# A change to a kernel

A Trainium2 kernel in raw Bass. Each change is traced through the code before it is run; then its result is given, and at the end why.

## The inputs

From the reference program:

~~~python
kernel_name = 'mk_decoder_preln_d1_seqx_r8_77fd4f'
~~~

The reference program's inputs, by name, type and shape:

~~~text
x: float32 [8, 128, 128]
ctx_1024: float32 [8, 128, 128]
mask_Bx1xSxS2_bk1: bool [8, 1, 128, 128]
L0_attn_Wq_w: float32 [128, 128]
L0_attn_Wq_b: float32 [128]
L0_attn_Wk_w: float32 [128, 128]
L0_attn_Wk_b: float32 [128]
L0_attn_Wv_w: float32 [128, 128]
L0_attn_Wv_b: float32 [128]
L0_attn_convq_w: float32 [128, 128, 3]
L0_attn_convq_b: float32 [128]
L0_attn_convk_w: float32 [128, 128, 3]
L0_attn_convk_b: float32 [128]
L0_attn_qproj_w: float32 [128, 256]
L0_attn_qproj_b: float32 [128]
L0_attn_kproj_w: float32 [128, 256]
L0_attn_kproj_b: float32 [128]
L0_attn_tau1_w: float32 [256, 1, 3]
L0_attn_tau1_b: float32 [256]
L0_attn_tau2_w: float32 [16, 256, 1]
L0_attn_tau2_b: float32 [16]
L0_attn_del1_w: float32 [256, 1, 3]
L0_attn_del1_b: float32 [256]
L0_attn_del2_w: float32 [16, 256, 1]
L0_attn_del2_b: float32 [16]
L0_attn_out_w: float32 [128, 128]
L0_attn_out_b: float32 [128]
L0_xattn_Wq: float32 [128, 128]
L0_xattn_bq: float32 [128]
L0_xattn_Wk: float32 [128, 128]
L0_xattn_bk: float32 [128]
L0_xattn_Wv: float32 [128, 128]
L0_xattn_bv: float32 [128]
L0_xattn_Wo: float32 [128, 128]
L0_xattn_bo: float32 [128]
L0_ffn_router_w: float32 [64, 128]
L0_ffn_e_bias: float32 [64]
L0_ffn_Wg: float32 [64, 128, 64]
L0_ffn_Wu: float32 [64, 128, 64]
L0_ffn_Wd: float32 [64, 64, 128]
L0_ffn_SWg: float32 [128, 128]
L0_ffn_SWu: float32 [128, 128]
L0_ffn_SWd: float32 [128, 128]
~~~

## The kernel

This version passes the check below. Parts that the changes do not touch are left out, as marked.

~~~python
from contextlib import ExitStack
import concourse.bass as bass
from concourse import mybir
F32 = mybir.dt.float32
F32R = mybir.dt.float32r
F16 = mybir.dt.float16
BF16 = mybir.dt.bfloat16
I32 = mybir.dt.int32
U8 = mybir.dt.uint8
ALU = mybir.AluOpType
ACT = mybir.ActivationFunctionType
AX = mybir.AxisListType
P = 128
B = 8
T = B * P
H, DK = 16, 8
G = 4
J = H // G
HALF = T // 2
E, I = 64, 64
PAIRS = E * I // P
GE = 8
# ... lines 23 to 26 left out
S_MAX = 2 * G
Q_PARTS, K_PARTS = (0, 1, 0), (0, 0, 1)
# ... lines 29 to 41 left out
PACK_A = dict(ident=P, cq=3 * P, qp1T=P, qp2T=P, cqb=1, qpb=1, ck=3 * P, kp1T=P, kp2T=P, ckb=1, kpb=1,
              wqT=P, wkT=P, tau1=6, tau1b=2, del1=6, del1b=2, tau2T=32, del2T=32, bq=1, bk=1, tau2b=1,
              wvT=P, bv=P, bo=P, del2b=H, woT=P)
FOLD_LAST = "kpb"
PACK_B = dict(wq=P, wk=P, wv=P, wo=P, bq=1, bk=1, bv=P, bo=P, routerT=E, e_bias=E)
def columns(pack):
    at, out = 0, {}
    for name, n in pack.items():
        out[name] = (at, at + n)
        at += n
    return out, at
def decoder_layer(nc, x, ctxT, mask, pack_a, pack_b, w3, rowsd, outT):
    cols_a, n_a = columns(PACK_A)
    cols_b, n_b = columns(PACK_B)
    with ExitStack() as ctx:
        def sb(name, shape, dt=F32):
            return ctx.enter_context(nc.sbuf_tensor(name, shape, dt))
        def sem(name):
            return ctx.enter_context(nc.semaphore(name))
        bank = [ctx.enter_context(nc.psum_tensor(f"bank{i}", [P, 512], F32)) for i in range(8)]
        split_rows = nc.dram_tensor("split_rows", (3, P, 3, T), F32, kind="Internal").ap()
        kept = cols_a["ident"][1]
        SPREAD = 2 * FIRST - 2
        pa = sb("pa", [P, n_a])
        pb = sb("pb", [P, n_b])
        A = lambda name: pa[:, cols_a[name][0]:cols_a[name][1]]
        Bw = lambda name: pb[:, cols_b[name][0]:cols_b[name][1]]
        ident = A("ident")
        ring = sb("ring", [P, RING, 3, P])
        xres = sb("xres", [P, B, P])
        xnT = sb("xnT", [P, B, P + 2])
        qin = sb("qin", [P, B, P + 2])
        kin = sb("kin", [P, B, P + 2])
        ctxs = sb("ctxs", [P, B, P])
        xn = sb("xn", [P, B, P])
        maskb = sb("maskb", [P, B, P], BF16)
        identb = sb("identb", [P, P], BF16)
        identr = sb("identr", [P, P], F32R)
        warm = sb("warm", [P, 1])
        stats = sb("stats", [P, B, 6])
# ... lines 82 to 88 stand in the diff
        edelta = sb("edelta", [P, B, H])
        qc = sb("qc", [P, B, P])
        kc = [qin[:, :, 1:1 + P], kin[:, :, 1:1 + P]]
        tauT = sb("tauT", [P, B, P])
        stack_sizes = (("spare", 22 * P), ("khl0", 2 * T), ("kst0", G * T), ("qhl", 2 * T), ("pick", 4 * G * P), ("kst1", G * T),
                       ("qst", G * T), ("kbd", 2 * G * J * P))
        stacks = sb("stacks", [P, sum(n for _, n in stack_sizes)], F32R)
        stack_at, begin = {}, 0
# ... lines 97 to 99 left out
        by_part = lambda name: stack_at[name].rearrange("p (a b t) -> p a b t", a=2, b=B)
        by_group = lambda name: stack_at[name].rearrange("p (g b t) -> p g b t", g=G, b=B)
        qhl = by_part("qhl")
        khl = [by_part("khl0"), sb("khl1", [P, 2, B, P], F32R)]
        pick = stack_at["pick"].rearrange("p (m g r) -> p m g r", m=4, g=G)
        qst = by_group("qst")
        kst = [by_group("kst0"), by_group("kst1")]
        kbd = stack_at["kbd"].rearrange("p (s g j t) -> p s g j t", s=2, g=G, j=J)
# ... lines 108 to 114 stand in the diff
        negmax = sb("negmax", [P, P], F32R)
        key_rows = sb("key_rows", [P, G])
        halves = sb("halves", [P, 1])
        on = sb("on", [P, H, DK])
        rec = sb("rec", [P, H])
        onT = sb("onT", [P, P])
        xhl = khl[1][:, :, :, :].rearrange("p a b t -> p a (b t)")
        flat_tau, flat_q = (t[:, :, :].rearrange("p b t -> p (b t)") for t in (tauT, qc))
        flat_k = kin[:, :, :].rearrange("p b t -> p (b t)")
        HB, HE = B // 2, B // 2 * E
# ... lines 125 to 128 left out
        low = sb("low", [P, GE, GE])
        top8 = edelta[:, 0:4, :].rearrange("p b h -> p (b h)").rearrange("p (b i) -> p b i", b=B)
        sel = pa[0:E, kept:kept + SPREAD * I].rearrange("p (e i) -> p e i", e=SPREAD)
        spread = conv[:, 2:4, :, :].rearrange("p a b t -> p (a b) t").rearrange("p (u b) t -> p u b t", u=ROWS)
# ... lines 133 to 138 left out
        sg = qin[:, :, 0:P]
        scaled = conv[:, 0, :, :]
# ... lines 141 to 145 left out
        ld_x, ld_f, ld_a, ld_b, ld_ctx, ld_mask = (sem(f"ld_{n}") for n in ("x", "f", "a", "b", "ctx", "mask"))
        ld_w = [sem(f"ld_w{i}") for i in range(RING)]
        dve_step = sem("dve_step")
        pool_step = sem("pool_step")
        warmed = sem("warmed")
        pads_ready = sem("pads_ready")
        xn_ready = sem("xn_ready")
        stats_ready = sem("stats_ready")
        bias_added = sem("bias_added")
        xT_done = sem("xT_done")
# ... lines 156 to 163 stand in the diff
        conv_done = sem("conv_done")
        gelu_done = sem("gelu_done")
        tau_done = sem("tau_done")
        tau_ready = sem("tau_ready")
        delta_done = sem("delta_done")
        delta_sum = sem("delta_sum")
        delta_ready = sem("delta_ready")
        q_done = sem("q_done")
        q_ready = sem("q_ready")
        k_done = sem("k_done")
# ... lines 174 to 190 left out
        rows_got = [{lo // 2: sem(f"rows_got{i}_{lo}") for lo in los} for i, los in enumerate(((4, 6), (4, 6), (0, 4)))]
        kbd_ready = [sem(f"kbd_ready{i}") for i in range(2)]
        picks_ready = sem("picks_ready")
# ... lines 194 to 196 left out
        const_ready = sem("const_ready")
# ... lines 198 to 214 left out
        rows_ready = sem("rows_ready")
# ... lines 216 to 234 left out
            def link(ins):
                ins.then_inc(step, 1)
                count[0] += 1
                eng.wait_ge(step, count[0])
            return link, count
        def normalise(eng, link, n, lo, hi, fused):
            v, y, a, vh = (nwt[:, i, lo:hi] for i in range(4))
            eng.wait_ge(stats_ready, B * n + hi)
            link(eng.tensor_scalar(v, mv[:, lo:hi, 1], EPS, None, ALU.add))
            link(eng.tensor_scalar(vh, v, -0.5, None, ALU.mult))
            link(eng.tensor_scalar(y.bitcast(I32), v.bitcast(I32), -0.5, RSQRT_MAGIC, ALU.mult, ALU.add))
            for _ in range(3):
                link(eng.tensor_tensor(a, vh, y, ALU.mult))
                link(eng.tensor_tensor(a, a, y, ALU.mult))
                if fused:
                    link(eng.scalar_tensor_tensor(out=y, in0=a, scalar=1.5, in1=y, op0=ALU.add, op1=ALU.mult))
                else:
                    link(eng.tensor_scalar(a, a, 1.5, None, ALU.add))
                    link(eng.tensor_tensor(y, y, a, ALU.mult))
            if n > 0:
                eng.wait_ge(xT_done, 2 * n - 1 + lo // 4)
            for b in range(lo, hi):
                eng.tensor_scalar(xn[:, b, :], xres[:, b, :], mv[:, b, 0:1], nwt[:, 1, b:b + 1],
                                  ALU.subtract, ALU.mult).then_inc(xn_ready, 1)
        def normalise_one(eng, link, n, b):
# ... lines 260 to 262 left out
            link(eng.tensor_scalar(v, mv[:, b, 1:2], EPS, None, ALU.add))
            eng.tensor_scalar(vh, mv[:, b, 1:2], EPS, -0.5, ALU.add, ALU.mult)
            link(eng.tensor_scalar(y.bitcast(I32), v.bitcast(I32), -0.5, RSQRT_MAGIC, ALU.mult, ALU.add))
            for _ in range(3):
                link(eng.tensor_scalar(a, vh, y, y, ALU.mult, ALU.mult))
                link(eng.tensor_scalar(y, a, 1.5, y, ALU.add, ALU.mult))
            eng.tensor_scalar(xn[:, b, :], xres[:, b, :], mv[:, b, 0:1], nwt[:, 1, b:b + 1],
                              ALU.subtract, ALU.mult).then_inc(xn_ready, 1)
        def add_bias(eng, bias, lo, hi, done):
            eng.wait_ge(xn_ready, done)
            eng.tensor_tensor(xres[:, lo:hi, :], xres[:, lo:hi, :],
                              bias.unsqueeze(1).broadcast_to([P, hi - lo, P]), ALU.add).then_inc(bias_added, 1)
# ... lines 275 to 289 left out
        def _(sp):
            sp.dma_start(xres[:, :, :], x.rearrange("(b p) d -> p b d", p=P)).then_inc(ld_x, 16)
            nf = cols_a[FOLD_LAST][1]
            sp.dma_start(pa[:, 0:nf], pack_a[:, 0:nf]).then_inc(ld_f, 16)
            sp.dma_start(pa[:, nf:n_a], pack_a[:, nf:n_a]).then_inc(ld_a, 16)
# ... lines 295 to 304 left out
            def put_rows(i, hl, first, parts):
                for m, a in enumerate(parts):
                    sp.dma_start(split_rows[i, :, m, P * first:T],
                                 hl[:, a, first:B, :].bitcast(F32).rearrange("p b t -> p (b t)")).then_inc(rows_put[i], 16)
            def get_rows(i, st, lo, hi, quarters):
                src = split_rows[i].rearrange("(g j d) m t -> j (d m) g t", g=G, j=J)
                for j in quarters:
                    sp.dma_start(st[32 * j + S_MAX:32 * j + 32, :, lo:hi, :].bitcast(F32).rearrange("p g b t -> p g (b t)"),
                                 src[j, :, :, P * lo:P * hi]).then_inc(rows_got[i][lo // 2], 16)
            def get_maxima(lo):
                for j in range(J):
                    sp.dma_start(kst[1][32 * j:32 * j + S_MAX, :, lo:lo + 4, :].bitcast(F32).rearrange("p g b t -> p g (b t)"),
                                 kst[0][32 * j:32 * j + S_MAX, :, 4:B, :].bitcast(F32).rearrange("p g b t -> p g (b t)"))\
                        .then_inc(maxima_got, 16)
            def move_rows(s):
# ... lines 320 to 330 left out
                if s == 6:
                    sp.wait_ge(khi_ready, 4)
                    sp.wait_ge(klo_ready, 4)
                    put_rows(2, khl[1], 0, K_PARTS)
# ... lines 335 to 344 left out
            put_rows(0, khl[0], 4, K_PARTS)
            sp.wait_ge(qhi_ready, 2)
            sp.wait_ge(qlo_ready, 2)
            put_rows(1, qhl, 4, Q_PARTS)
            sp.wait_ge(rows_ready, 3)
# ... lines 350 to 365 left out
            def coefficient_rows(n):
# ... lines 367 to 369 left out
                for r in range(2):
                    sp.dma_start(spread[I * r:I * r + I, n % ROWS, :, :].rearrange("p b t -> p (b t)"),
                                 rowsd[c, e0 + r:e0 + r + 1, :].broadcast_to([I, HALF])).then_inc(ld_c[n % ROWS], 16)
# ... lines 373 to 394 left out
        def _(pe):
            def half(t, c, shift=1):
                return t[:, 4 * c:4 * c + 4, shift:shift + P]
            def mm(out, lhsT, rhs, start=True, stop=True):
                return pe.matmul(out, lhsT, rhs, start=start, stop=stop)
            def turn_inputs(n, c, out):
                for b in range(4 * c, 4 * c + 4):
                    pe.wait_ge(xn_ready, B * n + b + 1)
                    last = pe.transpose(out[:, P * (b % 4):P * (b % 4) + P], xn[:, b, :], ident)
                last.then_inc(xT_done, 1)
            def stack(out, m, hl, c, g, signal):
# ... lines 406 to 444 stand in the diff
                for b in range(4 * c, 4 * c + 4):
                    last = mm(out[:, P * (b % 4):P * (b % 4) + P], xnT[:, b, 1:1 + P] if n == 0 else ctxs[:, b, :],
                              A("wvT") if n == 0 else Bw("wv"))
                last.then_inc(v_done, 1)
            pe.wait_ge(picks_ready, 1)
            pe.wait_ge(q_ready, 2)
            pe.wait_ge(khi_ready, 2)
# ... lines 452 to 468 left out
            def delta(lo, hi):
                pe.wait_ge(gelu_done, 6)
                for b in range(lo, hi):
                    for r in range(2):
                        last = mm(bank[7][:, H * b:H * b + H], gelu_of(r, b), pa[:, d0 + H * r:d0 + H * r + H],
                                  r == 0, r == 1)
                last.then_inc(delta_done, hi - lo)
# ... lines 476 to 481 left out
            def scores(s, g):
# ... lines 483 to 495 left out
                if n == 1:
                    pe.matmul(out[:, :].rearrange("p (g k) -> p g k", g=J), identb[:, :],
                              maskb[:, b, :].unsqueeze(1).broadcast_to([P, J, P]), start=True, stop=False)
                mm(out[:, :], qst[:, g, b, :], kbd[:, s % 2, g, :, :], n == 0, True).then_inc(scored, 1)
            def turn_max(s):
# ... lines 501 to 503 left out
                pe.matmul(bank[5][:, :], identr[:, :], qst[:, :, s % B, :], start=True, stop=False,
                          skip_group_check=True)
                pe.wait_ge(max_split, s + 1)
                pe.matmul(bank[5][:, :].rearrange("p (g t) -> p g t", g=G), negmax[:, :],
                          identr[:, :].unsqueeze(1).broadcast_to([P, G, P]), start=False, stop=True,
                          skip_group_check=True).then_inc(max_turned, 1)
            def scoresT(s, g):
# ... lines 511 to 517 left out
                if n == 1:
                    pe.matmul(out[:, :].rearrange("p (g q) -> p g q", g=J), maskb[:, b, :],
                              identb[:, :].unsqueeze(1).broadcast_to([P, J, P]), start=True, stop=False)
                mm(out[:, :], kst[n][:, g, b, :], qbd[:, s % 2, g, :, :], n == 0, True).then_inc(scoredT, 1)
            def pv(s, g):
# ... lines 523 to 526 left out
                for j in range(J):
                    last = mm(bank[4][32 * j:32 * j + DK + 1, P * g:P * g + P], vs[s // B][:, s % B, J * g + j, :],
                              probs[:, i % 8, j, :])
                last.then_inc(pv_done, 1)
            def turn_out(s):
                pe.wait_ge(o_copied, s + 1)
                wait(pe, residual, s)
                for g in range(G):
                    last = pe.transpose(bank[6][:, P * g:P * g + P], oT[:, g, :], ident)
                last.then_inc(o_turned, 1)
            def turn_on(s):
                pe.wait_ge(normed, s + 1)
                pe.transpose(bank[6][:, 0:P], on[:, :, :].rearrange("p h d -> p (h d)"), ident)\
                    .then_inc(on_turned, 1)
            def project(s):
                pe.wait_ge(on_copied, s + 1)
                mm(bank[6][:, P:2 * P], onT[:, :], A("woT") if s < B else Bw("wo")).then_inc(projected, 1)
            def second_inputs(c):
                pe.wait_ge(v_copied, 4)
                pe.wait_ge(qst_ready, G + 2 * c)
                turn_inputs(1, c, bank[7])
            def second_queries(c):
                pe.wait_ge(xT_copied, 3 + c)
                mm(bank[7][:, :], Bw("wq"), half(xnT, c)).then_inc(q_done, 1)
# ... lines 551 to 558 left out
            def router_scores(c, out):
                pe.wait_ge(x3T_ready, c + 1)
                for b in range(4 * c, 4 * c + 4):
                    last = mm(out[:, E * (b % 4):E * (b % 4) + E], xnT[:, b, 1:1 + P], pb[:, r0:r1])
                last.then_inc(logits_done, 1)
# ... lines 564 to 574 left out
            for s in range(STEPS + 1):
                now, ahead = s < STEPS, s + 1 < STEPS
                inputs, making = {6: 0, 10: 1}.get(s), {7: 0, 11: 1}.get(s)
                early = ahead and making is None
# ... lines 579 to 647 left out
                if s == STEPS - 2:
                    turn_inputs(2, 0, bank[7])
# ... lines 650 to 653 left out
            def accumulate_residual(b):
                pe.wait_ge(residual, B + b + 1)
                pe.matmul(bank[b // 4][:, P * (b % 4):P * (b % 4) + P], xres[:, b, :], ident,
                          start=(b % 4 == 0), stop=False, skip_group_check=True)
            def products(n, of=(0, 1)):
# ... lines 659 to 661 left out
                for m in of:
# ... lines 663 to 665 left out
                    mm(out[:, :], whi(pair)[:, m, :], xh, True, False)
                    mm(out[:, :], whi(pair)[:, m, :], xl, False, False)
                    mm(out[:, :], wlo(pair)[:, m, :], xh, False, True).then_inc(signal, 1)
            def turn_coefficients(c):
                pe.wait_ge(coef_ready, c + 1)
                for b in range(4):
                    last = pe.transpose(bank[6 - 5 * c][0:E, P * b:P * b + P], coef[:, b, :], ident)
                last.then_inc(rowsT_done, 1)
# ... lines 674 to 684 left out
            def down(n, cols):
                w, pair = n % 4, n % PER_HALF
                acc, stop = bank[n // PER_HALF][:, cols], pair == PER_HALF - 1
                pe.matmul(acc, whi(pair)[:, 2, :], hhi[:, w, cols], start=False, stop=False, skip_group_check=True)
                pe.matmul(acc, whi(pair)[:, 2, :], hlo[:, w, cols], start=False, stop=False, skip_group_check=True)
                pe.matmul(acc, wlo(pair)[:, 2, :], hhi[:, w, cols], start=False, stop=stop,
                          skip_group_check=True).then_inc(down_done, 1)
            def unit(n):
# ... lines 693 to 714 left out
                if 1 <= n < FIRST:
                    wait(pe, h_done, n - 1)
                    mm(bank[6 + p][:, :], sel[:, 2 * n - 2:2 * n, :].rearrange("p e i -> p (e i)"),
# ... lines 718 to 723 left out
                if n == 5:
                    turn_inputs(2, 1, bank[1])
# ... lines 726 to 731 left out
                pe.wait_ge(last_hlo, i + 1)
                down(UNITS - 1, slice(2 * P * i, 2 * P * i + 2 * P))
        @block.scalar
        def _(act):
            def half(t, c, shift=0):
                return t[:, 4 * c:4 * c + 4, shift:shift + P]
            def four(b):
                return bank[b][:, :].rearrange("p (b t) -> p b t", b=4)
# ... lines 740 to 762 stand in the diff
                act.wait_ge(k_stacked, G * (2 * n + c) + g + 1)
                act.activation(half(kst[n][:, g, :, :], c), four(b), ACT.Identity,
                               bias=key_rows[:, g:g + 1]).then_inc(kst_ready, 1)
            act.wait_ge(ld_a, 16)
            t0 = cols_a["tau2T"][0]
            act.activation(tau2r[:, :, :, :].rearrange("p r h d -> p (r h) d"),
# ... lines 769 to 782 stand in the diff
                    act.activation(gelu_half(r, b), conv[:, 2 + r, b:b + 4, :], ACT.Gelu).then_inc(gelu_done, 1)
            for c in range(2):
                act.wait_ge(tau_done, c + 1)
                act.activation(half(tauT, c), four(3 + c), ACT.Sigmoid, bias=A("tau2b")).then_inc(tau_ready, 1)
# ... lines 787 to 799 stand in the diff
                high_keys(1, c, 1 + c, Bw("bk"))
            for g in range(G):
                stacked_keys(0, 0, g, 7 - 7 * (g % 2))
            act.wait_ge(rows_ready, 3)
            act.wait_ge(kst_ready, G)
            for j in range(2):
                r = slice(32 * j, 32 * j + 32)
                last = act.activation(kbd[r, 0, :, j, :], kst[0][r, :, 0, :].bitcast(F32), ACT.Copy)
            last.then_inc(kbd_first_high, 1)
            act.activation(warm[:, :], xnT[:, 0, 0:1], ACT.Exp).then_inc(exp_loaded, 1)
            def delta_weights(c):
# ... lines 811 to 815 left out
                act.activation(d, d, ACT.Exp, scale=0.5, bias=halves[:, :]).then_inc(delta_ready, 1)
            def copy_o(s):
                act.wait_ge(pv_done, G * s + G)
                wait(act, o_turned, s)
                act.activation(oT[:, :, :].rearrange("p g t -> p (g t)"), bank[4][:, :], ACT.Copy)\
                    .then_inc(o_copied, 1)
            def copy_on(s):
                act.wait_ge(on_turned, s + 1)
                wait(act, projected, s)
                act.activation(onT[:, :], bank[6][:, 0:P], ACT.Copy).then_inc(on_copied, 1)
# ... lines 826 to 831 left out
            def queries_with_max(s):
                act.wait_ge(max_turned, s + 1)
                wait(act, scoredT, G * (s - 1))
                for j in range(J - 1 if s < B else 2):
                    r = slice(32 * j, 32 * j + 32)
                    last = act.activation(qbd[r, s % 2, :, j, :], bank[5][r, :].rearrange("p (g t) -> p g t", g=G),
                                          ACT.Copy)
                last.then_inc(qbd_high, 1)
            def expert_inputs(c, b):
                act.wait_ge(xT_done, 4 + c + 1)
                act.activation(half(xnT, c, 1), four(b), ACT.Copy).then_inc(x3T_ready, 1)
                act.activation(xhl[:, 0, HALF * c:HALF * c + HALF].rearrange("p (b t) -> p b t", b=4),
                               four(b), ACT.Copy).then_inc(xhi_ready, 1)
# ... lines 845 to 847 left out
            def high_weights(pair):
                act.wait_ge(ld_w[pair % RING], loaded(pair))
                act.activation(whi(pair), ring[:, pair % RING, :, :], ACT.Copy).then_inc(whi_ready, 1)
            def second_stacked(c, g):
                act.wait_ge(q_stacked, G * (1 + c) + g + 1)
                act.activation(half(qst[:, g, :, :], c), four(7), ACT.Copy).then_inc(qst_ready, 1)
            for s in range(STEPS + 1):
                inputs, making = {6: 0, 10: 1}.get(s), {7: 0, 11: 1}.get(s)
                if making is not None:
                    act.wait_ge(q_done, 3 + making)
                    act.activation(half(qhl[:, 0, :, :], making), four(7), ACT.Identity, bias=Bw("bq"))\
# ... lines 859 to 886 left out
            def unit(n):
                p = n % 2
                act.wait_ge(gate_done, n + 1)
                out = sg[:, 4 * p:4 * p + 4, :] if n < FIRST else four(2 + p)
                if n == UNITS - 1:
                    for i in (0, 2):
                        act.activation(sg[:, 4 * p + i:4 * p + i + 2, :], four(2 + p)[:, i:i + 2, :], ACT.Silu)\
                            .then_inc(silu_done, 1)
                else:
                    act.activation(out, four(2 + p), ACT.Silu).then_inc(silu_done, 1)
# ... lines 897 to 909 left out
                if n == PER_HALF + LAG + 1:
                    act.wait_ge(down_done, PER_HALF)
                    act.activation(outs[:, 0, :], bank[0][:, :], ACT.Copy).then_inc(out_copied, 1)
            def last_high_products():
                n = UNITS - 1
                act.wait_ge(down_done, n - 3)
                for i in (0, 2):
                    act.wait_ge(h_done, n + 1 + i // 2)
                    act.activation(hhi[:, n % 4, P * i:P * i + 2 * P].rearrange("p (b t) -> p b t", b=2),
                                   hx[n % 4][:, i:i + 2, :], ACT.Copy).then_inc(hhi_ready, 1)
            def copy_rows(c, b):
                act.wait_ge(rowsT_done, c + 1)
                act.activation(coef_rows[:, c, :], bank[b][0:E, :], ACT.Copy).then_inc(rowsT_copied, 1)
            def high_product(n):
                act.wait_ge(h_done, n + 1)
                wait(act, down_done, n - 3)
                act.activation(hhi[:, n % 4, :].rearrange("p (b t) -> p b t", b=4), hx[n % 4],
                               ACT.Copy).then_inc(hhi_ready, 1)
# ... lines 928 to 930 left out
            for i in range(2):
                act.wait_ge(down_done, UNITS + 1)
                act.activation(outs[:, 1, 2 * P * i:2 * P * i + 2 * P], bank[1][:, 2 * P * i:2 * P * i + 2 * P], ACT.Copy)\
                    .then_inc(out_copied, 1)
        @block.vector
        def _(dve):
# ... lines 937 to 940 left out
            def half(t, c, shift=0):
                return t[:, 4 * c:4 * c + 4, shift:shift + P]
            def four(b):
                return bank[b][:, :].rearrange("p (b t) -> p b t", b=4)
            dve.wait_ge(ld_x, 16)
            for b in range(B):
                dve.bn_stats(stats[:, b, :], xres[:, b, :]).then_inc(dve_step, 1)
            steps[0] += B
            dve.wait_ge(dve_step, steps[0])
            for b in range(B):
                dve.bn_aggr(mv[:, b, :], stats[:, b, :]).then_inc(stats_ready, 1)
            dve.wait_ge(ld_f, 16)
            dve.tensor_reduce(key_rows[:, :].unsqueeze(2).unsqueeze(3),
# ... lines 954 to 965 stand in the diff
                    dve.wait_ge(conv_part, 2 * n + r + 1)
                    y = conv[:, 2 * n + r, :, :]
                    link(dve.scalar_tensor_tensor(out=y, in0=xnT[:, :, 1:1 + P], scalar=pa[:, w0 + 1:w0 + 2],
                                                  in1=y, op0=ALU.mult, op1=ALU.add))
                    dve.scalar_tensor_tensor(out=y, in0=xnT[:, :, 2:2 + P], scalar=pa[:, w0 + 2:w0 + 3],
                                             in1=y, op0=ALU.mult, op1=ALU.add).then_inc(conv_done, 1)
            dve.wait_ge(ld_a, 16)
# ... lines 973 to 985 stand in the diff
            def values(n, c, bias, b0):
                dve.wait_ge(v_done, 2 * n + (c + 1 if n else 2 - c))
                for b in range(4 * c, 4 * c + 4):
                    last = dve.tensor_tensor(
                        vs[n][:, b, :, 0:DK],
                        bank[b0][:, P * (b % 4):P * (b % 4) + P].rearrange("p (h d) -> p h d", h=H),
                        bias.rearrange("p (h d) -> p h d", h=H), ALU.add)
                last.then_inc(v_copied, 1)
            for c in range(2):
                dve.wait_ge(q_done, c + 1)
                dve.wait_ge(tau_ready, c + 1)
                dve.scalar_tensor_tensor(out=half(qc, c), in0=four(5 + c), scalar=foldb[:, 0:1], in1=half(tauT, c),
                                         op0=ALU.add, op1=ALU.mult).then_inc(q_ready, 1)
            def low_queries(n, c):
                dve.wait_ge(qhi_ready, 2 * n + c + 1)
                dve.tensor_tensor(half(qhl[:, 1, :, :], c), half(qc, c), half(qhl[:, 0, :, :], c).bitcast(F32),
                                  ALU.subtract).then_inc(qlo_ready, 1)
            def low_keys(n, c, b, bias):
                dve.wait_ge(khi_ready, 2 * n + c + 1)
# ... lines 1005 to 1015 stand in the diff
                dve.wait_ge(q_stacked, g + 1)
                dve.tensor_copy(half(qst[:, g, :, :], 0), four(5 + g % 2)).then_inc(qst_ready, 1)
            dve.wait_ge(kst_ready, G)
            for j in range(2, J):
                r = slice(32 * j, 32 * j + 32)
                last = dve.tensor_copy(kbd[r, 0, :, j, :], kst[0][r, :, 0, :].bitcast(F32))
            last.then_inc(kbd_first, 1)
            low_keys(1, 1, 2, Bw("bk"))
            def maximum(s, g):
                i = G * s + g
                dve.wait_ge(scored, i + 1)
                dve.tensor_reduce(rawmax[:, s % 2, g, :].unsqueeze(2), bank[i % 2][:, :].rearrange("p (j k) -> p j k", j=J),
                                  AX.X, ALU.max, negate=True).then_inc(maxed, 1)
            def split_max(s):
# ... lines 1030 to 1032 left out
                link(dve.tensor_copy(cols[:, :, :, 0:1], rawmax[:, s % 2, :, :].unsqueeze(3)))
                dve.tensor_tensor(cols[:, :, :, 1:2], rawmax[:, s % 2, :, :].unsqueeze(3),
                                  cols[:, :, :, 0:1].bitcast(F32), ALU.subtract).then_inc(max_split, 1)
            def queries_with_max(s):
                dve.wait_ge(max_turned, s + 1)
                wait(dve, scoredT, G * (s - 1))
                for j in range(J - 1 if s < B else 2, J):
                    r = slice(32 * j, 32 * j + 32)
                    last = dve.tensor_copy(qbd[r, s % 2, :, j, :], bank[5][r, :].rearrange("p (g t) -> p g t", g=G))
                last.then_inc(qbd_ready, 1)
            def norm(s):
                dve.wait_ge(o_turned, s + 1)
                o = bank[6][:, :].rearrange("p (h c) -> p h c", h=H)
                link(dve.reciprocal(rec[:, :].unsqueeze(2), o[:, :, DK:DK + 1]))
                wait(dve, on_turned, s)
                dve.tensor_tensor(on[:, :, :], o[:, :, 0:DK], rec[:, :].unsqueeze(2).broadcast_to([P, H, DK]),
                                  ALU.mult).then_inc(normed, 1)
            def add_residual(s):
# ... lines 1051 to 1053 left out
                dve.tensor_tensor(xres[:, b, :], xres[:, b, :], bank[6][:, P:2 * P], ALU.add).then_inc(residual, 1)
# ... lines 1055 to 1060 left out
            def router_space(*spaces):
# ... lines 1062 to 1067 left out
                biased = scratch(HE)
# ... lines 1069 to 1071 left out
                return biased, a4, b4, rounds, gs, rank, wsum
# ... lines 1073 to 1075 left out
            def first_sigmoids():
                dve.wait_ge(scores_ready, 1)
                link(dve.tensor_scalar(sc[:, 0:HB, :], sc[:, 0:HB, :], 1.0, None, ALU.add))
                link(dve.reciprocal(sc[:, 0:HB, :], sc[:, 0:HB, :]))
            def score_with_bias(c):
                dve.wait_ge(scores_ready, c + 1)
                link(dve.tensor_tensor(router[c][0].rearrange("p (b e) -> p b e", b=HB), sc[:, 0:HB, :],
                                       Bw("e_bias").unsqueeze(1).broadcast_to([P, HB, E]), ALU.add))
# ... lines 1084 to 1167 left out
            def coefficients(c):
                wsum = router[0][6] if c == 0 else second_sum
                dve.scalar_tensor_tensor(out=coef[:, :, :], in0=coef[:, :, :], scalar=ROUTE_SCALE,
                                         in1=wsum.unsqueeze(2).broadcast_to([P, HB, E]), op0=ALU.mult,
                                         op1=ALU.mult).then_inc(coef_ready, 1)
# ... lines 1173 to 1175 left out
            low_s, at = cells(bank[7], HE, 4)
            low_a, at = cells(bank[7], at, 2)
            low_b, at = cells(bank[7], at, 2)
            second_equal = bank[6][:, 0:HE].rearrange("p (b g f) -> p b g f", b=HB, g=GE)
            least, at = cells(bank[6], HE, 2)
            high_p, at = cells(bank[6], at, 1)
            next_p, at = cells(bank[6], at, 1)
            least_p, at = cells(bank[6], at, 1)
            top_p, at = cells(bank[6], at, 1)
            sums_p, at = cells(bank[6], at, 1)
            second_sum = bank[6][:, at:at + HB]
            high_s, at = cells(flat_k, 0, 4)
            high_a, at = cells(flat_k, at, 2)
            high_b, at = cells(flat_k, at, 2)
            greatest, at = cells(flat_k, at, 2)
            high_k, at = cells(flat_k, at, 1)
            next_k, at = cells(flat_k, at, 1)
            greatest_k, at = cells(flat_k, at, 1)
            next_top, at = cells(flat_k, at, 1)
            sums_k, at = cells(flat_k, at, 1)
            second_rank = flat_k[:, at:at + NG]
            def second_bias():
                dve.wait_ge(scores_ready, 2)
                for lo, out in ((0, low_s), (4, high_s)):
                    eighths = second_scores.rearrange("p (b g e) -> p b g e", b=HB, g=GE)[:, :, :, lo:lo + 4]
                    bias = Bw("e_bias").rearrange("p (g e) -> p g e", g=GE)[:, :, lo:lo + 4]
# ... lines 1202 to 1246 left out
            def second_stacked(c, g):
                dve.wait_ge(q_stacked, G * (1 + c) + g + 1)
                dve.tensor_copy(half(qst[:, g, :, :], c), four(5)).then_inc(qst_odd, 1)
            dve.wait_ge(rows_ready, 3)
            dve.wait_ge(ones_ready, 2)
            def delta_bias(c):
                dve.wait_ge(delta_done, 4 * c + 4)
                dve.tensor_tensor(edelta[:, 4 * c:4 * c + 4, :],
                                  bank[7][:, 4 * H * c:4 * H * c + 4 * H].rearrange("p (b h) -> p b h", b=4),
                                  A("del2b").unsqueeze(1).broadcast_to([P, 4, H]), ALU.add).then_inc(delta_sum, 1)
# ... lines 1257 to 1260 left out
            for s in range(STEPS + 1):
                ahead = s + 1 < STEPS
                early = ahead and s not in (7, 11)
# ... lines 1264 to 1270 left out
                    dve.scalar_tensor_tensor(out=half(qhl[:, 1, :, :], c), in0=four(7), scalar=Bw("bq"),
                                             in1=half(qhl[:, 0, :, :], c).bitcast(F32), op0=ALU.add,
                                             op1=ALU.subtract).then_inc(qlo_ready, 1)
# ... lines 1274 to 1315 left out
            def early_product(n):
# ... lines 1317 to 1319 left out
                dve.tensor_tensor(hx[n], sg[:, 4 * p:4 * p + 4, :], four(4 + p), ALU.mult).then_inc(gate_scaled, 1)
# ... lines 1321 to 1323 left out
            def early_coefficients(n):
                dve.wait_ge(gate_scaled, n + 1)
                dve.wait_ge(coefb_done, n)
                dve.tensor_tensor(hx[n], hx[n], four(6 + n % 2), ALU.mult).then_inc(h_done, 1)
# ... lines 1328 to 1338 left out
            def scale_gate(n):
                p = n % 2
                gate, out = four(2 + p), scaled[:, 4 * p:4 * p + 4, :]
# ... lines 1342 to 1344 left out
                else:
                    dve.wait_ge(ld_c[n % ROWS], spread_in(n))
                    dve.tensor_tensor(out, gate, spread[:, n % ROWS, :, :], ALU.mult).then_inc(gate_scaled, 1)
            def unit(n):
# ... lines 1349 to 1353 left out
                dve.tensor_tensor(hx[n % 4], scaled[:, 4 * p:4 * p + 4, :], four(4 + p), ALU.mult).then_inc(h_done, 1)
            def last_unit():
# ... lines 1356 to 1360 left out
                for i in (0, 2):
                    two = slice(4 * p + i, 4 * p + i + 2)
                    dve.wait_ge(silu_done, n + 1 + i // 2)
                    dve.tensor_tensor(scaled[:, two, :], sg[:, two, :], spread[:, n % ROWS, i:i + 2, :],
                                      ALU.mult).then_inc(gate_scaled, 1)
                    dve.wait_ge(gate_scaled, n + 1 + i // 2)
                    dve.tensor_tensor(hx[w][:, i:i + 2, :], scaled[:, two, :], four(4 + p)[:, i:i + 2, :],
                                      ALU.mult).then_inc(h_done, 1)
# ... lines 1369 to 1408 left out
                if n == 24:
                    take_eight(1)
                if n == 25:
                    keep_scores(1)
                if n == 26:
                    sum_scores(1)
                if n == 27:
                    coefficients(1)
# ... lines 1417 to 1425 stand in the diff
            pool.memset(negmax[:, :].bitcast(F32), 0.0).then_inc(ones_ready, 1)
            pool.memset(low[:, :, :], 0.0).then_inc(ones_ready, 1)
            pool.wait_ge(ones_ready, 3)
# ... lines 1429 to 1435 stand in the diff
            pool.wait_ge(kbd_first, 1)
            add_bias(pool, A("bo"), 0, B, B)
            pool.wait_ge(ld_mask, 16)
            pool.wait_ge(max_split, 1)
            pool.tensor_scalar(maskb[:, :, :], masku[:, :, :], MASKED, None, ALU.mult).then_inc(mask_ready, 1)
            pool.wait_ge(mask_ready, 1)
            pool.wait_ge(k_done, 2)
            pool.wait_ge(tau_done, 2)
# ... lines 1444 to 1446 left out
            for c in range(2):
# ... lines 1448 to 1450 left out
                pool.tensor_tensor(v0, v0, edelta[:, 4 * c:4 * c + 4, :].rearrange("p b h -> p (b h)").unsqueeze(2)
                                   .broadcast_to([P, 4 * H, DK + 1]), ALU.mult).then_inc(values_scaled, 1)
# ... lines 1453 to 1455 left out
            pool.tensor_copy(sel[:, :, :], ident[0:E, 0:SPREAD].unsqueeze(2).broadcast_to([E, SPREAD, I])).then_inc(sel_ready, 1)
# ... lines 1457 to 1461 left out
            def low_inputs(c):
                pool.wait_ge(xhi_ready, c + 1)
                pool.wait_ge(x3T_ready, c + 1)
                pool.tensor_tensor(xhl[:, 1, HALF * c:HALF * c + HALF].rearrange("p (b t) -> p b t", b=4),
                                   xnT[:, 4 * c:4 * c + 4, 1:1 + P],
# ... lines 1467 to 1510 left out
def kernel(**inputs):
# ... lines 1512 to 1519 left out
    row = lambda v: np.broadcast_to(v.reshape(1, -1), (P, v.size))
    taps = lambda w: w.transpose(0, 2, 1).reshape(P, 3 * P)
    second = lambda w: w.reshape(H, P, 2).transpose(1, 2, 0).reshape(P, 2 * H)
    part_a = dict(
        ident=np.eye(P, dtype=np.float32),
        ones_rows=col(np.float32(np.arange(P) % 32 < 2)), wqT=att("Wq_w").T, wkT=att("Wk_w").T, wvT=att("Wv_w").T,
        cq=taps(att("convq_w")), ck=taps(att("convk_w")),
        qp1T=att("qproj_w")[:, :P].T, qp2T=att("qproj_w")[:, P:].T,
        kp1T=att("kproj_w")[:, :P].T, kp2T=att("kproj_w")[:, P:].T,
        tau1=att("tau1_w").reshape(P, 6), tau1b=att("tau1_b").reshape(P, 2),
        del1=att("del1_w").reshape(P, 6), del1b=att("del1_b").reshape(P, 2),
        tau2T=second(att("tau2_w")), del2T=second(att("del2_w")),
        bq=col(att("Wq_b")), bk=col(att("Wk_b")), cqb=col(att("convq_b")), ckb=col(att("convk_b")),
        qpb=col(att("qproj_b")), kpb=col(att("kproj_b")),
        tau2b=col(np.broadcast_to(att("tau2_b").reshape(H, 1), (H, DK))),
        woT=att("out_w").T, bv=row(att("Wv_b")), bo=row(att("out_b")), del2b=row(att("del2_b")))
    part_b = dict(wq=xat("Wq"), wk=xat("Wk"), wv=xat("Wv"), wo=xat("Wo"), bq=col(xat("bq")), bk=col(xat("bk")),
# ... lines 1537 to 1556 left out
~~~

## The check

Each version is built for the chip and then run in the instruction-level simulator with its race detector on. The run must end, and the outputs must be finite and agree with the reference within bounds. A version can fail by a data race, a semaphore race, a deadlock, NaN or inf, wrong values, a read of memory that it has not written, or a refusal by the build. The simulator fills memory that was never written with NaN and refuses most reads of bytes that still belong to an earlier tile.

## Change 1, to the kernel above

~~~diff
--- before.py
+++ after.py
@@ -82,7 +82,10 @@
         mv = sb("mv", [P, B, 2])
         nwt = sb("nwt", [P, 4, B])
         oT = sb("oT", [P, G, P])
-        foldq = oT[:, 0:3, :]
+        convq = oT[:, 0:3, :]
+        folds = [t[:, :, :].rearrange("p b t -> p (b t)")[:, 0:3 * P].rearrange("p (k o) -> p k o", k=3) for t in (qin, kin)]
+        natural = qin[:, :, :].rearrange("p b t -> p (b t)")[:, 4 * P:6 * P].rearrange("p (n i) -> p n i", n=2)
+        negbias = sb("negbias", [P, 2])
         foldb = sb("foldb", [P, 2])
         conv = sb("conv", [P, 4, B, P])
         probs = conv[:, :, :, :].rearrange("p a b t -> p (a b t)").rearrange("p (i j t) -> p i j t", i=8, j=J)
@@ -108,7 +111,7 @@
         qbd = sb("qbd", [P, 2, G, J, P], F32R)
         vs = [sb(f"vs{n}", [P, B, H, DK + 1]) for n in range(2)]
         early = vs[1][:, :, :, :].rearrange("p b h d -> p (b h d)")
-        foldk = early[:, 0:3 * P].rearrange("p (k o) -> p k o", k=3)
+        convk = early[:, 0:3 * P].rearrange("p (k o) -> p k o", k=3)
         tau2r = early[:, 3 * P:5 * P].rearrange("p (r h d) -> p r h d", r=2, h=H)
         masku = early[:, 5 * P:7 * P].bitcast(U8).rearrange("p (b t) -> p b t", b=B)
         rawmax = sb("rawmax", [P, 2, G, J])
@@ -156,8 +159,13 @@
         xT_copied = sem("xT_copied")
         folded = sem("folded")
         fold_copied = sem("fold_copied")
-        in_done = sem("in_done")
-        in_copied = sem("in_copied")
+        natural_done = sem("natural_done")
+        natural_copied = sem("natural_copied")
+        composed = sem("composed")
+        compose_copied = sem("compose_copied")
+        bias_summed = sem("bias_summed")
+        bias_folded = sem("bias_folded")
+        bias_negated = sem("bias_negated")
         v_done = sem("v_done")
         v_copied = sem("v_copied")
         conv_part = sem("conv_part")
@@ -406,39 +414,63 @@
                 mm(out[:, :], pick[:, m, g, :], hl[:, 0, 4 * c:4 * c + 4, :], True, False)
                 mm(out[:, :], pick[:, m + 1, g, :], hl[:, 1, 4 * c:4 * c + 4, :], False, True).then_inc(signal, 1)
             pe.wait_ge(ld_f, 16)
-            for n, (conv_w, proj, bias) in enumerate((("cq", "qp2T", "cqb"), ("ck", "kp2T", "ckb"))):
+            def fold(n, conv_w, proj, added):
                 for k in range(3):
                     c0 = cols_a[conv_w][0] + P * k
-                    mm(bank[2 + n][:, P * k:P * k + P], pa[:, c0:c0 + P], A(proj))
-                mm(bank[4][:, n:n + 1], A(proj), A(bias)).then_inc(folded, 1)
+                    last = mm(bank[2 + n][:, P * k:P * k + P], pa[:, c0:c0 + P], A(proj), True, k != 1)
+                    if k == 1:
+                        last = mm(bank[2 + n][:, P:2 * P], ident, A(added), False, True)
+                last.then_inc(folded, 1)
+            def compose(n):
+                pe.wait_ge(fold_copied, n + 1)
+                mm(bank[5 + n][:, 0:3 * P], natural[:, n, :], folds[n][:, :, :].rearrange("p k o -> p (k o)"))\
+                    .then_inc(composed, 1)
+            def sum_bias(n, proj, conv_bias, bias):
+                mm(bank[4][:, n:n + 1], A(proj), A(conv_bias), True, False)
+                for k in range(3):
+                    last = mm(bank[4][:, n:n + 1], folds[n][:, k, :], A(bias), False, k == 2)
+                last.then_inc(bias_summed, 1)
+            def convolve(n, weights, c, out):
+                for k in range(3):
+                    mm(out[:, :], weights[:, k, :], half(xnT, c, k), k == 0, False)
+                edges = out[:, :].rearrange("p (b t) -> p b t", b=4)
+                for k, t in ((0, 0), (2, P - 1)):
+                    last = pe.matmul(edges[:, :, t:t + 1], folds[n][:, k, :],
+                                     negbias[:, n:n + 1].unsqueeze(2).broadcast_to([P, 4, 1]), start=False, stop=k == 2,
+                                     skip_group_check=True)
+                return last
+            fold(0, "cq", "qp2T", "qp1T")
+            pe.wait_ge(ld_a, 16)
+            for n, w in enumerate(("wqT", "wkT")):
+                last = pe.transpose(bank[0][:, P * n:P * n + P], A(w), ident)
+            last.then_inc(natural_done, 1)
+            fold(1, "ck", "kp2T", "kp1T")
+            pe.wait_ge(natural_copied, 1)
+            compose(0)
+            sum_bias(0, "qp2T", "cqb", "bq")
+            turn_inputs(0, 0, bank[0])
+            compose(1)
+            sum_bias(1, "kp2T", "ckb", "bk")
+            turn_inputs(0, 1, bank[1])
+            pe.wait_ge(pads_ready, 2)
+            pe.wait_ge(bias_negated, 1)
+            pe.wait_ge(bias_folded, 2)
             for c in range(2):
-                turn_inputs(0, c, bank[c])
-            pe.wait_ge(ld_a, 16)
+                pe.wait_ge(xT_copied, c + 1)
+                pe.wait_ge(compose_copied, c + 1)
+                convolve(0, convq, c, bank[5 + c]).then_inc(q_done, 1)
+            def time_scales():
+                pe.wait_ge(gelu_done, 2)
+                pe.wait_ge(const_ready, 1)
+                for c in range(2):
+                    for r in range(2):
+                        last = mm(bank[3 + c][:, :], tau2r[:, r, :, :], conv[:, r, 4 * c:4 * c + 4, :], r == 0, r == 1)
+                    last.then_inc(tau_done, 1)
+            convolve(1, convk, 0, bank[7]).then_inc(k_done, 1)
+            time_scales()
+            convolve(1, convk, 1, bank[0]).then_inc(k_done, 1)
             pe.wait_ge(ld_ctx, 16)
             pe.wait_ge(ld_b, 16)
-            pe.wait_ge(pads_ready, 6)
-            for c in range(2):
-                pe.wait_ge(xT_copied, c + 1)
-                mm(bank[5 + c][:, :], A("wqT"), half(xnT, c)).then_inc(in_done, 1)
-            for c in range(2):
-                mm(bank[7 - 7 * c][:, :], A("wkT"), half(xnT, c)).then_inc(in_done, 1)
-            pe.wait_ge(fold_copied, 4)
-            pe.wait_ge(in_copied, 2)
-            for c in range(2):
-                for k in range(3):
-                    last = mm(bank[5 + c][:, :], foldq[:, k, :], half(qin, c, k), k == 0, k == 2)
-                last.then_inc(q_done, 1)
-            pe.wait_ge(gelu_done, 2)
-            pe.wait_ge(const_ready, 1)
-            for c in range(2):
-                for r in range(2):
-                    last = mm(bank[3 + c][:, :], tau2r[:, r, :, :], conv[:, r, 4 * c:4 * c + 4, :], r == 0, r == 1)
-                last.then_inc(tau_done, 1)
-            pe.wait_ge(in_copied, 4)
-            for c in range(2):
-                for k in range(3):
-                    last = mm(bank[7 - 7 * c][:, :], foldk[:, k, :], half(kin, c, k), k == 0, k == 2)
-                last.then_inc(k_done, 1)
             for c in range(2):
                 mm(bank[1 + c][:, :], Bw("wk"), ctxs[:, 4 * c:4 * c + 4, :]).then_inc(k2_done, 1)
             def values(n, c, out):
@@ -740,23 +772,35 @@
             def copy_inputs(n, c, b):
                 act.wait_ge(xT_done, 2 * n + c + 1)
                 act.activation(half(xnT, c, 1), four(b), ACT.Copy).then_inc(xT_copied, 1)
-            act.wait_ge(pads_ready, 6)
+            act.wait_ge(pads_ready, 2)
             act.activation(warm[:, :], xnT[:, 0, 0:1], ACT.Gelu).then_inc(warmed, 1)
             act.wait_ge(keys_ready, 1)
-            for g in range(G):
+            def fill_keys(g):
                 act.activation(kst[0][:, g, 4:B, :].rearrange("p b t -> p (b t)"),
                                xnT[:, 0, 0:1].broadcast_to([P, HALF]), ACT.Identity,
                                bias=key_rows[:, g:g + 1]).then_inc(kst_filled, 1)
+            def copy_fold(n):
+                act.wait_ge(folded, n + 1)
+                act.activation(folds[n][:, :, :].rearrange("p k o -> p (k o)"), bank[2 + n][:, 0:3 * P], ACT.Copy)\
+                    .then_inc(fold_copied, 1)
+            def copy_composed(n, dst):
+                act.wait_ge(composed, n + 1)
+                act.activation(dst[:, :, :].rearrange("p k o -> p (k o)"), bank[5 + n][:, 0:3 * P], ACT.Copy)\
+                    .then_inc(compose_copied, 1)
+            fill_keys(0)
+            copy_fold(0)
+            act.wait_ge(natural_done, 1)
+            act.activation(natural[:, :, :].rearrange("p n i -> p (n i)"), bank[0][:, 0:2 * P], ACT.Copy)\
+                .then_inc(natural_copied, 1)
+            copy_fold(1)
+            copy_composed(0, convq)
             copy_inputs(0, 0, 0)
+            copy_composed(1, convk)
             copy_inputs(0, 1, 1)
             def first_tap(n, r, w, bias):
                 w0, b0 = cols_a[w][0] + 3 * r, cols_a[bias][0] + r
                 act.activation(conv[:, 2 * n + r, :, :], xnT[:, :, 0:P], ACT.Identity,
                                bias=pa[:, b0:b0 + 1], scale=pa[:, w0:w0 + 1]).then_inc(conv_part, 1)
-            def biased(dst, n, bias, banks):
-                for c in range(2):
-                    act.wait_ge(in_done, 2 * n + c + 1)
-                    act.activation(half(dst, c, 1), four(banks[c]), ACT.Identity, bias=A(bias)).then_inc(in_copied, 1)
             def high_keys(n, c, b, bias):
                 act.activation(half(khl[n][:, 0, :, :], c), four(b), ACT.Identity, bias=bias).then_inc(khi_ready, 1)
             def stacked_keys(n, c, g, b=7):
@@ -769,14 +813,15 @@
                            pa[:, t0:t0 + 2 * H].unsqueeze(2).broadcast_to([P, 2 * H, DK]), ACT.Copy).then_inc(const_ready, 1)
             act.wait_ge(xT_copied, 2)
             first_tap(0, 0, "tau1", "tau1b")
-            biased(qin, 0, "bq", (5, 6))
             first_tap(0, 1, "tau1", "tau1b")
+            fill_keys(1)
+            fill_keys(2)
             first_tap(1, 0, "del1", "del1b")
-            biased(kin, 1, "bk", (7, 0))
-            first_tap(1, 1, "del1", "del1b")
             for r in range(2):
                 act.wait_ge(conv_done, r + 1)
                 act.activation(conv[:, r, :, :], conv[:, r, :, :], ACT.Gelu).then_inc(gelu_done, 1)
+            first_tap(1, 1, "del1", "del1b")
+            fill_keys(3)
             for r in range(2):
                 act.wait_ge(conv_done, 3 + r)
                 for b in (0, 4):
@@ -787,13 +832,13 @@
             def high_queries(c):
                 act.wait_ge(q_ready, c + 1)
                 act.activation(half(qhl[:, 0, :, :], c), half(qc, c), ACT.Copy).then_inc(qhi_ready, 1)
+            act.wait_ge(bias_folded, 2)
+            high_queries(0)
+            high_queries(1)
             act.wait_ge(k_done, 1)
-            act.wait_ge(fold_copied, 4)
             high_keys(0, 0, 7, foldb[:, 1:2])
-            high_queries(0)
             act.wait_ge(k_done, 2)
             high_keys(0, 1, 0, foldb[:, 1:2])
-            high_queries(1)
             act.wait_ge(ld_b, 16)
             for c in range(2):
                 act.wait_ge(k2_done, c + 1)
@@ -954,12 +999,20 @@
                               ident.rearrange("p (j m c) -> p m j c", j=J, c=2)[:, 0:G, :, :], AX.XY, ALU.add)\
                 .then_inc(keys_ready, 1)
             normalise(dve, link, 0, 0, B, True)
-            for n, (dst, proj) in enumerate(((foldq, "qp1T"), (foldk, "kp1T"))):
-                dve.wait_ge(folded, n + 1)
-                link(dve.tensor_copy(dst[:, :, :].rearrange("p k o -> p (k o)"), bank[2 + n][:, 0:3 * P]))
-                dve.tensor_tensor(dst[:, 1, :], dst[:, 1, :], A(proj), ALU.add).then_inc(fold_copied, 1)
+            dve.wait_ge(ld_a, 16)
+            for n, bias in enumerate(("bq", "bk")):
+                last = dve.tensor_scalar(negbias[:, n:n + 1], A(bias), -1.0, None, ALU.mult)
+            last.then_inc(bias_negated, 1)
+            for at in range(3):
+                for m in (Q_PARTS[at], 2 + K_PARTS[at]):
+                    rows = pick[:, m, :, :].rearrange("p g r -> p (g r)").rearrange("p (h r) -> p h r", h=H)
+                    dve.wait_ge(rows_ready, 2)
+                    last = dve.tensor_copy(rows[:, :, S_MAX:32].rearrange("p h (d a) -> p h a d", a=3)[:, :, at, :],
+                                           ident.rearrange("p (h d) -> p h d", h=H))
+            last.then_inc(picks_ready, 1)
             for n, bias in enumerate(("qpb", "kpb")):
-                dve.tensor_tensor(foldb[:, n:n + 1], bank[4][:, n:n + 1], A(bias), ALU.add).then_inc(fold_copied, 1)
+                dve.wait_ge(bias_summed, n + 1)
+                dve.tensor_tensor(foldb[:, n:n + 1], bank[4][:, n:n + 1], A(bias), ALU.add).then_inc(bias_folded, 1)
             def later_taps(n, w):
                 for r in range(2):
                     w0 = cols_a[w][0] + 3 * r
@@ -973,13 +1026,6 @@
             dve.wait_ge(xT_copied, 2)
             later_taps(0, "tau1")
             later_taps(1, "del1")
-            for at in range(3):
-                for m in (Q_PARTS[at], 2 + K_PARTS[at]):
-                    rows = pick[:, m, :, :].rearrange("p g r -> p (g r)").rearrange("p (h r) -> p h r", h=H)
-                    dve.wait_ge(rows_ready, 3)
-                    last = dve.tensor_copy(rows[:, :, S_MAX:32].rearrange("p h (d a) -> p h a d", a=3)[:, :, at, :],
-                                           ident.rearrange("p (h d) -> p h d", h=H))
-            last.then_inc(picks_ready, 1)
             dve.tensor_copy(identb[:, :], ident).then_inc(dve_step, 1)
             dve.tensor_copy(identr[:, :], ident).then_inc(dve_step, 1)
             steps[0] += 2
@@ -1005,11 +1051,10 @@
                 dve.scalar_tensor_tensor(out=half(khl[n][:, 1, :, :], c), in0=four(b), scalar=bias,
                                          in1=half(khl[n][:, 0, :, :], c).bitcast(F32), op0=ALU.add,
                                          op1=ALU.subtract).then_inc(klo_ready, 1)
-            dve.wait_ge(fold_copied, 4)
+            low_queries(0, 0)
             low_keys(0, 0, 7, foldb[:, 1:2])
-            low_queries(0, 0)
+            low_queries(0, 1)
             low_keys(0, 1, 0, foldb[:, 1:2])
-            low_queries(0, 1)
             dve.wait_ge(ld_b, 16)
             low_keys(1, 0, 1, Bw("bk"))
             for g in range(G):
@@ -1417,9 +1462,8 @@
             last_unit()
         @block.gpsimd
         def _(pool):
-            for t in (xnT, qin, kin):
-                pool.memset(t[:, :, 0:1], 0.0).then_inc(pads_ready, 1)
-                pool.memset(t[:, :, P + 1:P + 2], 0.0).then_inc(pads_ready, 1)
+            pool.memset(xnT[:, :, 0:1], 0.0).then_inc(pads_ready, 1)
+            pool.memset(xnT[:, :, P + 1:P + 2], 0.0).then_inc(pads_ready, 1)
             pool.memset(kbd[:, :, :, :, :].bitcast(F32), 0.0).then_inc(rows_ready, 1)
             pool.memset(pick[:, :, :, :].bitcast(F32), 0.0).then_inc(rows_ready, 1)
             pool.memset(vs[0][:, :, :, DK:DK + 1], 1.0).then_inc(ones_ready, 1)
@@ -1429,7 +1473,7 @@
             for g in range(1, GE):
                 pool.memset(low[:, g, 0:g], 1.0).then_inc(ones_ready, 1)
             pool.memset(halves[:, :], 0.5).then_inc(halves_ready, 1)
-            pool.wait_ge(fold_copied, 4)
+            pool.wait_ge(xn_ready, B)
             pool.memset(qbd[:, :, :, :, :].bitcast(F32), 0.0).then_inc(rows_ready, 1)
             pool.memset(qst[:, :, 4:B, :].bitcast(F32), 0.0).then_inc(qst_cleared, 1)
             pool.wait_ge(ld_a, 16)
~~~

### Trace

1. Hunks in order.
- Tensors: `convq` takes `oT[:, 0:3, :]`; `folds` lies in flat `qin`/`kin` columns 0 to 383; `natural` lies in flat `qin` 512 to 767; `negbias` is new. `convk` takes `foldk`'s place in `vs[1]`.
- Semaphores: `in_done`/`in_copied` go; natural, composed, bias_summed, bias_folded and bias_negated come.
- PE: `fold`, `compose`, `sum_bias`, `convolve` over banks 0 and 2 to 7; the input projections go.
- ACT: copies of folds, natural and composed weights; `fill_keys` split; `high_queries` moved.
- DVE: `negbias`, the pick loop moved with `rows_ready` 2, `foldb` gated by `bias_summed`; low queries and keys reordered.
- Pool: pads only for `xnT`; `wait_ge(xn_ready, B)` replaces `fold_copied` 4.

2. Is the algebra kept? `folds[k]` is lhsT, [mid, out]. `natural` is the transpose of `wqT`, [mid, in], so `natural.T @ folds` is [in, out], the right lhsT for `half(xnT, c, k)`. The bias sums tap k times `bq` for all three taps plus qp2·cqb. At t=0 tap 0 sees a pad, at t=127 tap 2 does; `((0, 0), (2, P - 1))` with `negbias` takes those two terms away. The values agree.

3. Are the accumulations legal? In `fold`, k=1 starts in columns 128 to 255 of bank 2 and the `ident` matmul adds there before k=2 starts and clears the bits; data stays. In bank 4, `sum_bias(0)` ends its group before `sum_bias(1)` starts, so clearing the bits harms nothing. In `convolve` only k=0 starts, and the edge matmuls add to set bits on 4 columns at step 128. No sum is lost. The final `stop=True` is on the matmul of the t=127 columns; the Trainium skill gives `last_mm` no effect on hardware.

4. Who writes the weights before they are read? `compose(0)` waits `fold_copied` 1 and `natural_copied` 1; `compose(1)` waits `fold_copied` 2. `convolve(0, convq, 0)` waits `compose_copied` 1, and c=1 waits 2, which also covers `convk`. `bq`, `bk` and `wqT` follow `ld_a`; `cqb` and `ckb` come inside `nf`. `negbias` is covered by `bias_negated`, incremented on the last of two ordered DVE writes. All reads have a writer.

5. Are the aliases safe? `folds[0]` is last read by `convolve(0)`, `folds[1]` by the second `convolve(1)`, which increments `k_done` to 2. The printed Pool code waits `k_done` 2 and `tau_done` 2 before the left-out lines that may fill `kc`. `natural` and `folds[0]` are disjoint, 512 against 384. `qin`/`kin` pads have no printed reader left: `kc` uses 1:1+P, and `sg` is listed as its own view. Space shrinks to two added words per partition.

6. Is a PSUM bank reused too early? Bank 0: transposes of weights, ACT copy, `natural_copied` waited on before `turn_inputs(0, 0, bank[0])`; then `xT_copied` 1 precedes `convolve(..., 1, bank[0])`. Bank 5 is copied (`compose_copied` 1) before `convolve(0)`, bank 6 likewise with 2. Bank 3 is copied before `compose(1)` and then used by tau. Bank 4's second use in `time_scales` follows `bias_folded` 2. These close.

7. Bank 4 has one more pair. PE runs:
`sum_bias(0, ...)` → `bias_summed` 1; `turn_inputs(0, 0, bank[0])`, which waits `xn_ready` 1 to 4; `compose(1)`, which waits `fold_copied` 2; `sum_bias(1, ...)`, which writes `bank[4][:, 1:2]` four times.
DVE runs for n=0 `dve.wait_ge(bias_summed, 1)` and reads `bank[4][:, 0:1]`.
Does anything put that read before `sum_bias(1)`, or after it? For "before", PE would have to wait on `bias_folded` 1; its only such wait, `pe.wait_ge(bias_folded, 2)`, comes after `turn_inputs(0, 1, ...)`. The `xn_ready` waits are met in `normalise`, ahead of the read. `fold_copied` now comes from ACT, which has not waited on DVE's fold. For "after", DVE would have to wait for 2, but waits for 1.

8. Does the difference of columns rescue it? Both accesses cover all 128 partitions of bank 4, so every quadrant is shared. The Trainium skill's PSUM page says a TensorE write and a VectorE read in one bank and quadrant collide even at disjoint columns, and that guarding must go by bank and quadrant. The removed code was different: its fold loop waited `folded` 2 on DVE before either `foldb` read, so both columns of bank 4 were complete.

9. Can the times actually meet? After xn tile 3, PE has at least the last of the four transposes, a 384-column `compose(1)` and then `sum_bias(1)`. DVE has four more `xn` operations, two `negbias`, six pick copies, then the read. Both are of the order of a few microseconds, so overlap is possible and not certain; in the order of semaphores it is simply unordered.

10. Semaphore counts: `pads_ready` is raised twice and waited for at 2. `rows_ready` 2 is met by the `kbd` and `pick` memsets, issued in order by Pool before the `qbd` memset. `kst_filled` still gets four increments. `k_done` and `q_done` get two each from this part. `gelu_done` 1 and 2 still come from the tau halves, since `first_tap(1, 1)` follows them and counts in `conv_part` only.

11. Is there a cycle? ACT: `copy_fold(0)`, natural, `copy_fold(1)`, `copy_composed(0)`, inputs 0, `copy_composed(1)`, inputs 1; PE produces in the same order. `tau_done` needs `gelu_done` 2, which needs DVE taps and `conv_part` 1 and 2, issued earlier. `high_queries` needs `q_ready`, which needs `tau_ready`, issued earlier on ACT. DVE's `low_queries(0, 0)` waits `qhi_ready` 1, which ACT reaches before `high_keys`. No cycle appears. `foldb` reaches its DVE reader through `bias_folded` 2, PE, `q_done`, so that same-engine read is ordered.

12. Weighing: the arithmetic, aliases and counts hold. An open place is `bank[4]`, where the DVE read of column 0 and PE's `sum_bias(1)` are unordered in the same bank and quadrants. The forecast is a data race as a PSUM bank conflict; a pass remains possible if the detector compares only bytes or the times miss each other.

Verdict before the run: it fails with a data race (chance of passing: 36 in 100).

### Result

The version failed with a data race.

~~~text
PsumBankConflict: PSUM bank conflict (core 0): DVE READ(bank4) and the earlier PE WRITE(bank4) both use PSUM bank 4, partitions 0-31, and nothing orders them: the earlier instruction is PE instruction #24 and engine DVE is only synchronized with PE instructions through #15.
Prior Instruction I-499 :  PE Matmult out=[dt.float32@bank4_set+1:[[512, 128], [1, 1]]] in=[dt.float32@pa_set+1749:[[2279, 128], [1, 1]], dt.float32@kin_set+256:[[1040, 128], [1, 128]]] start_tensor_calc=False stop_tensor_calc=True tile_size=(128, 128) tile_position=(0, 0)  update:S[bias_summed]++1
Current Instruction I-3447 : DVE TensorTensor wait:S[bias_summed]>=1 out=[dt.float32@foldb_set:[[2, 128], [1, 1]]] in=[dt.float32@bank4_set:[[512, 128], [1, 1]], dt.float32@pa_set+769:[[2279, 128], [1, 1]]] op=AluOpType.add  update:S[bias_folded]++1
~~~

## Why change 1 failed

Another version passed the same check. Against the failing version:

~~~diff
--- before.py
+++ after.py
@@ -432,11 +432,11 @@
                 last.then_inc(bias_summed, 1)
             def convolve(n, weights, c, out):
                 for k in range(3):
-                    mm(out[:, :], weights[:, k, :], half(xnT, c, k), k == 0, False)
+                    mm(out[:, :], weights[:, k, :], half(xnT, c, k), k == 0, k == 2)
                 edges = out[:, :].rearrange("p (b t) -> p b t", b=4)
                 for k, t in ((0, 0), (2, P - 1)):
                     last = pe.matmul(edges[:, :, t:t + 1], folds[n][:, k, :],
-                                     negbias[:, n:n + 1].unsqueeze(2).broadcast_to([P, 4, 1]), start=False, stop=k == 2,
+                                     negbias[:, n:n + 1].unsqueeze(2).broadcast_to([P, 4, 1]), start=False, stop=True,
                                      skip_group_check=True)
                 return last
             fold(0, "cq", "qp2T", "qp1T")
@@ -1010,8 +1010,8 @@
                     last = dve.tensor_copy(rows[:, :, S_MAX:32].rearrange("p h (d a) -> p h a d", a=3)[:, :, at, :],
                                            ident.rearrange("p (h d) -> p h d", h=H))
             last.then_inc(picks_ready, 1)
+            dve.wait_ge(bias_summed, 2)
             for n, bias in enumerate(("qpb", "kpb")):
-                dve.wait_ge(bias_summed, n + 1)
                 dve.tensor_tensor(foldb[:, n:n + 1], bank[4][:, n:n + 1], A(bias), ALU.add).then_inc(bias_folded, 1)
             def later_taps(n, w):
                 for r in range(2):
~~~

The message names the pair: the DVE `tensor_tensor` into `foldb`, waiting `bias_summed` >= 1, reads bank 4, while the last matmul of `sum_bias(1, "kp2T", "ckb", "bk")` writes bank 4. Its operand `kin_set+256` is `folds[1][:, 2, :]`, so it is the k=2 matmul of the second sum.

DVE's loop waits `dve.wait_ge(bias_summed, n + 1)`, so for n=0 it is released by `sum_bias(0, ...)`. PE goes on to `sum_bias(1, ...)` with no wait on `bias_folded` before it; `pe.wait_ge(bias_folded, 2)` comes later. The columns differ (0 and 1), but both use bank 4 and the same partitions.

The repair's `dve.wait_ge(bias_summed, 2)` ahead of the loop makes both columns complete before either read: a cure. The `stop` changes in the other hunk do not touch this pair.

The deciding rule is in the Trainium skill's PSUM page: a TensorE write and a VectorE read of one bank and quadrant at once raise `PSUM_COLLISION`, disjoint columns included. On hardware the error, and possibly a wrong read, would come whenever the two overlap in time; this version was not run there.

The trace in hindsight. The forecast was right. Steps 7 and 8 decided it: the wait for 1, the missing PE wait, the shared quadrants. The result settles step 12's doubt whether "the detector compares only bytes": it goes by bank and partitions, and reports missing order. Step 8 also names what protected the old loop: its wait on `folded` 2 came before both `foldb` reads. One remark in step 5 is wrong against the code: `sg` is no separate view, since `sg = qin[:, :, 0:P]` takes in pad column 0 of `qin`, and `flat_k` spans the pads of `kin`; the printed `Silu` activations write `sg`, so no printed line needs the old zeros there, and the forecast does not rest on it. The message shows no error in the other steps. Step 9's overlap in time was an estimate, which the message does not need. Step 5 rested partly on left-out lines for the later use of `kc`. Step 3 accepted `stop=k == 2`; the repair changes it, but no message shows that it mattered.

To carry over. When one PSUM bank collects several results that another engine reads one by one, and a wait for all of them is replaced by a wait per result, check whether the matmul engine may write the bank's next column while the first is read: order goes by bank and quadrant, not by column.
